# A change to a kernel

A Trainium2 kernel in raw Bass. Each change is traced through the code before it is run; then its result is given, and at the end why.

## The inputs

From the reference program:

~~~python
kernel_name = 'mk_seq_preln_d2_jaxref_r8_25da86'
~~~

The reference program's inputs, by name, type and shape:

~~~text
L0_attn_x: float32 [4, 512, 256]
L0_attn_Wq: float32 [256, 256]
L0_attn_bq: float32 [256]
L0_attn_Wk: float32 [256, 256]
L0_attn_bk: float32 [256]
L0_attn_Wv: float32 [256, 256]
L0_attn_bv: float32 [256]
L0_attn_Wo: float32 [256, 256]
L0_attn_bo: float32 [256]
L0_ffn_gate_w: float32 [16, 256]
L0_ffn_W1: float32 [16, 176, 256]
L0_ffn_W2: float32 [16, 256, 176]
L0_ffn_W3: float32 [16, 176, 256]
L0_ffn_Ws1: float32 [352, 256]
L0_ffn_Ws2: float32 [256, 352]
L0_ffn_Ws3: float32 [352, 256]
L1_attn_Wq: float32 [256, 256]
L1_attn_bq: float32 [256]
L1_attn_Wk: float32 [64, 256]
L1_attn_bk: float32 [64]
L1_attn_Wv: float32 [64, 256]
L1_attn_bv: float32 [64]
L1_attn_Wo: float32 [256, 256]
L1_attn_bo: float32 [256]
L1_ffn_gate_w: float32 [256, 64]
L1_ffn_bias: float32 [64]
L1_ffn_w_gate: float32 [64, 256, 96]
L1_ffn_w_up: float32 [64, 256, 96]
L1_ffn_w_down: float32 [64, 96, 256]
L1_ffn_ws_gate: float32 [256, 96]
L1_ffn_ws_up: float32 [256, 96]
L1_ffn_ws_down: float32 [96, 256]
~~~

## The kernel

This version passes the check below. Parts that the changes do not touch are left out, as marked.

~~~python
from contextlib import ExitStack
import concourse.bass as bass
import numpy as np
from concourse import mybir
ALU = mybir.AluOpType
ACT = mybir.ActivationFunctionType
AX = mybir.AxisListType
# ... lines 8 to 13 stand in the diff
B, S, H = 4, 512, 256
T = B * S
NT = T // P
TB = S // P
KH = H // P
HQ = 4
HB = 16
# ... lines 21 to 26 stand in the diff
    def __init__(self, name, d, nq, nkv, causal, scale, pairs):
        self.name, self.d, self.nq, self.nkv, self.causal, self.scale, self.pairs = (
            name, d, nq, nkv, causal, scale, pairs)
        self.rows = len(pairs) * d
        self.blocks = B * nq // HB
        self.groups = self.blocks * HB // HQ
# ... lines 33 to 37 left out
def runs(parts):
    out = []
    for n, p in enumerate(parts):
# ... lines 41 to 61 left out
def layernorm_statistics(nc, c, tag):
    with ExitStack() as ctx:
# ... lines 64 to 73 left out
        def _(dve):
            with dve.Fori(0, NT) as t:
                nc.vector.bn_stats(stats[:, ds(t * 6, 6)], c["resid"][:, ds(t * H, H)]).then_inc(stats_done, 1)
# ... lines 77 to 80 left out
            nc.vector.tensor_scalar(var[:, :], mean_var[:, :, 1], 1e-5, None, ALU.add).then_inc(var_done, 1)
# ... lines 82 to 84 left out
            nc.vector.tensor_tensor(work[:, :], c["rstd"][:, :], c["rstd"][:, :], ALU.mult).then_inc(step_done, 1)
            dve.wait_ge(step_done, 2)
            nc.vector.tensor_tensor(work[:, :], work[:, :], var[:, :], ALU.mult).then_inc(step_done, 1)
            dve.wait_ge(step_done, 3)
            nc.vector.tensor_scalar(work[:, :], work[:, :], -0.5, 1.5, ALU.mult, ALU.add).then_inc(step_done, 1)
            dve.wait_ge(step_done, 4)
            nc.vector.tensor_tensor(c["rstd"][:, :], c["rstd"][:, :], work[:, :], ALU.mult).then_inc(step_done, 1)
# ... lines 92 to 95 left out
def load_constants(nc, c, d):
    with ExitStack() as ctx:
# ... lines 98 to 101 left out
        def _(sp):
# ... lines 103 to 107 left out
            sp.wait_ge(loaded, 16 * (B + 2))
        @block.vector
        def _(dve):
            dve.wait_ge(loaded, 16 * (B + 2))
            nc.vector.tensor_copy(c["masks"][:, :, :], masks[:, :, :])
def project(nc, c, d, L):
# ... lines 114 to 118 left out
    NF = KH + KT
    with ExitStack() as ctx:
        def sb(name, shape, dt=F32):
            return ctx.enter_context(nc.sbuf_tensor(f"{name}_{n}", shape, dt))
        def sem(name):
            return semaphore(nc, c, f"{name}_{n}")
# ... lines 125 to 130 left out
        xnt = sb("xnt", [P, KH, S])
        qk = sb("qk", [P, NF, S])
        rest = sb("rest", [P, NF, S])
        parts = sb("parts", [P, 3, NF, S], BF16)
# ... lines 135 to 138 left out
        weights_in, xn_ready, t_ready, xnt_ready, qk_ready, v_ready = (
            sem(x) for x in ("weights_in", "xn_ready", "t_ready", "xnt_ready", "qk_ready", "v_ready"))
        qk_biased, rope_swapped, rope_cos, rope_sin, roped = (
            sem(x) for x in ("qk_biased", "rope_swapped", "rope_cos", "rope_sin", "roped"))
        part0, rest1, part1, part2, v_out, parts_stored, v_stored, ones_set = (
            sem(x) for x in ("part0", "rest1", "part1", "part2", "v_out", "parts_stored", "v_stored", "ones_set"))
        dve_passed = sem("dve_passed")
# ... lines 146 to 152 left out
        def _(sp):
# ... lines 154 to 164 left out
            with sp.Fori(0, B) as b:
# ... lines 166 to 171 left out
                for part, ready in ((0, part0), (1, part1), (2, part2)):
                    sp.wait_ge(ready, b + 1)
                    qd, kd = d[f"{n}_qd"], d[f"{n}_kd"]
                    for m in range(KH):
                        h8 = P // L.d
                        blk = b if rope else b * 2 + m
                        dst = qd[part, ds(blk, 1), :, (m * h8 if rope else 0):(m + 1) * h8 if rope else HB, :]
                        sp.dma_start(dst.rearrange("o e h t -> (o h) e t"), parts[:, part, m, :]).then_inc(
                            parts_stored, 16)
                    for m in range(k_stores):
                        if rope:
                            dst, src = kd[part, ds(b, 1), :, m * 8:(m + 1) * 8, :], parts[:, part, KH + m, :]
                        else:
                            dst, src = kd[part, ds(b * 2 + m, 1)], parts[m * 32:(m + 1) * 32, part, KH, :]
# ... lines 186 to 298 left out
def attend(nc, c, d, L):
    n = L.name
    G, U = L.groups, 4
# ... lines 302 to 306 left out
    with ExitStack() as ctx:
        def sb(name, shape, dt=F32):
            return ctx.enter_context(nc.sbuf_tensor(f"{name}_{n}", shape, dt))
        def sem(name):
            return semaphore(nc, c, f"{name}_{n}")
# ... lines 312 to 323 left out
        loaded = [sem(f"loaded{u}") for u in range(U)]
        fill_set = sem("fill_set")
        ones_set, pool_passed = sem("ones_set_k"), sem("pool_passed")
        max_scores, max_taken = sem("max_scores"), sem("max_taken")
        neg0, neg_r1, neg1, neg_split = sem("neg0"), sem("neg_r1"), sem("neg1"), sem("neg_split")
        turned, neg_stored, neg_loaded = sem("turned"), sem("neg_stored"), sem("neg_loaded")
        scores, exps, values_used, mixed_copied, mixed_stored = (
            sem("scores"), sem("exps"), sem("values_used"), sem("mixed_copied"), sem("mixed_stored"))
# ... lines 332 to 341 left out
        def _(sp):
            sp.wait_ge(ones_set, 3 * U)
            def load(i, u):
                for part, at, count in q_runs:
                    src = d[f"{n}_qd"][part, ds(i, 1), :, u * HQ:(u + 1) * HQ, :].rearrange(
                        "o e h t -> o e (h t)").to_broadcast([count, L.d, HQ * S])
                    sp.dma_start(q[u][at * L.d:(at + count) * L.d, :, :].rearrange("p h t -> p (h t)"),
                                 src).then_inc(loaded[u], 16)
                w = L.kv_of_group
                for at, count in k_climbs:
                    src = d[f"{n}_kd"][0:count, ds(i, 1), :, u * w:(u + 1) * w, :].rearrange(
                        "c o e h t -> (o c) e (h t)")
                    sp.dma_start(k[u][at * L.d:(at + count) * L.d, :], src).then_inc(loaded[u], 16)
                sp.dma_start(v[u][:, :, :], d[f"{n}_vd"][ds(i * U + u, 1)].rearrange(
                    "o (t p) w -> p (o t) w", p=P)).then_inc(loaded[u], 16)
            def negated(g, u):
# ... lines 358 to 361 left out
                for part in range(3):
                    c0 = part % 2 * HQ * TB
                    sp.dma_start(q[u][M_ROW + part:M_ROW + part + 1, :, :].rearrange(
                        "o h (t b e) -> o (h t) b e", b=TB, e=QUAD), blocks[part // 2, c0:c0 + HQ * TB]).then_inc(
# ... lines 366 to 379 left out
        def _(pool):
# ... lines 381 to 386 left out
            def step(pool, i, u, known):
                g = i * U + u
                if known > 1:
                    pool.wait_ge(mixed_copied, g - 1)
                    pool.wait_ge(mixed_stored, (g - 2) * 16)
                    pool.sem_inc(pool_passed, 1)
                    pool.dma_start(d[f"{n}_od"][ds((g - 2) * P, P), :], mixed[:, u % 2, :]).then_inc(mixed_stored, 16)
# ... lines 394 to 398 left out
            pool.wait_ge(mixed_stored, 16 * G)
        @block.vector
        def _(dve):
            def split(g, s, part, known):
                if part == 0:
                    dve.wait_ge(max_taken, (g + 1) * 16)
                    nc.vector.tensor_scalar(neg_parts[:, s, 0, :], row_max[:, s, :], -1.0, None, ALU.mult).then_inc(
                        neg0, 1)
                if part == 1:
                    dve.wait_ge(neg0, g + 1)
                    nc.vector.scalar_tensor_tensor(neg_rest[:, s, :], row_max[:, s, :], -1.0, neg_parts[:, s, 0, :],
                                                   ALU.mult, ALU.subtract).then_inc(neg_r1, 1)
                if part == 2:
                    dve.wait_ge(neg_r1, g + 1)
                    nc.vector.tensor_copy(neg_parts[:, s, 1, :], neg_rest[:, s, :]).then_inc(neg1, 1)
                if part == 3:
                    dve.wait_ge(neg1, g + 1)
                    nc.vector.tensor_tensor(neg_parts[:, s, 2, :], neg_rest[:, s, :], neg_parts[:, s, 1, :],
                                            ALU.subtract).then_inc(neg_split, 1)
                if part == 4:
                    dve.wait_ge(neg_split, g + 1)
                    if known > 1:
                        dve.wait_ge(neg_stored, (g - 1) * 16)
                    nc.vector.transpose(neg_turned[:, s, :],
                                        neg_parts[:, s, :, :].rearrange("p c n -> p (c n)")).then_inc(turned, 1)
            def step(dve, i, u, known):
                g = i * U + u
                s, first = u % 2, u * HQ * TB
                for t in range(TB):
                    for h in range(HQ):
                        x = t * HQ + h
                        dve.wait_ge(max_scores, g * 16 + x + 1)
                        width = (t + 1) * P if L.causal else S
# ... lines 432 to 444 stand in the diff
                act.wait_ge(values_used, (g + 1) * TB)
                if not isinstance(g, int) or g > 1:
                    act.wait_ge(mixed_stored, (g - 1) * 16)
                nc.scalar.copy(mixed[:, s, :], ps_o[:, :]).then_inc(mixed_copied, 1)
            def step(act, i, u, known):
                g = i * U + u
                for x in range(8):
# ... lines 452 to 454 left out
                    if known > 0 and pair == 0:
# ... lines 456 to 458 left out
                    if x == 2 and known > 0:
                        copy_mixed(g - 1, (u + 1) % 2)
            body_of_groups(act, step)
            copy_mixed(G - 1, (G - 1) % 2)
# ... lines 463 to 525 left out
def join(nc, c, d, L):
    n = L.name
    with ExitStack() as ctx:
        def sb(name, shape, dt=F32):
            return ctx.enter_context(nc.sbuf_tensor(f"{name}_{n}", shape, dt))
        def sem(name):
            return semaphore(nc, c, f"{name}_{n}")
# ... lines 533 to 535 left out
        ps_y = ctx.enter_context(nc.psum_tensor(f"ps_y_{n}", [P, 2, TB, H], F32))
        wo_in, biased = sem("wo_in"), sem("biased")
        rows_in = [sem("rows_in0"), sem("rows_in1")]
        inverted, divided, projected, added = sem("inverted"), sem("divided"), sem("projected"), sem("added")
# ... lines 540 to 553 left out
        def _(pool):
            with pool.Fori(0, NT) as t:
                nc.gpsimd.tensor_tensor(c["resid"][:, ds(t * H, H)], c["resid"][:, ds(t * H, H)], c["bo"][:, :],
                                        ALU.add).then_inc(biased, 1)
        @block.vector
        def _(dve):
            dve.wait_ge(biased, NT)
            def add(b):
                dve.wait_ge(projected, b + 1)
                r = c["resid"][:, b * TB * H:(b + 1) * TB * H]
                nc.vector.tensor_tensor(r, r, ps_y[:, b % 2, :, :].rearrange("p t f -> p (t f)"),
                                        ALU.add).then_inc(added, 1)
            for b in range(B):
# ... lines 567 to 569 left out
                nc.vector.tensor_tensor(num[:, b % 2, :, :], num[:, b % 2, :, :], den[:, b % 2, :, :],
                                        ALU.mult).then_inc(divided, 1)
# ... lines 572 to 575 left out
        def _(pe):
            pe.wait_ge(wo_in, 16)
            for b in range(B):
                pe.wait_ge(divided, b + 1)
                if b >= 2:
                    pe.wait_ge(added, b - 1)
                for t in range(TB):
                    for m in range(KH):
                        op = nc.tensor.matmul(ps_y[:, b % 2, t, :], num[:, b % 2, m, t * P:(t + 1) * P], wo[:, m, :],
                                              start=m == 0, stop=m == KH - 1)
                op.then_inc(projected, 1)
def normalised_rows(nc, c, d, n, experts):
    shared = n == "l1"
    F = 96
    with ExitStack() as ctx:
        def sb(name, shape, dt=F32):
            return ctx.enter_context(nc.sbuf_tensor(f"{name}_{n}f", shape, dt))
        def sem(name):
# ... lines 594 to 600 stand in the diff
            sem(x) for x in ("weights_in", "xn_ready", "t_ready", "xnt_ready", "l_ready", "l_out", "rows_kept",
                             "rows_used"))
        if shared:
            wsg, wsu, wsd = sb("wsg", [P, KH, F]), sb("wsu", [P, KH, F]), sb("wsd", [F, H])
            gate, hidden = sb("gate", [F, S]), sb("hidden", [F, S])
            ps_g = ctx.enter_context(nc.psum_tensor("ps_g_sh", [P, 2, S], F32))
# ... lines 607 to 613 stand in the diff
        def _(sp):
            sp.dma_start(wr[:, :, :], d[f"{n}_router"]).then_inc(weights_in, 16)
            if shared:
                sp.dma_start(wsg[:, :, :], d["l1_wsg"]).then_inc(weights_in, 16)
                sp.dma_start(wsu[:, :, :], d["l1_wsu"]).then_inc(weights_in, 16)
                sp.dma_start(wsd[:, :], d["l1_wsd"]).then_inc(weights_in, 16)
                with sp.Fori(0, B // 2) as b2:
                    for half in range(2):
                        sp.wait_ge(xn_ready, b2 * 2 + half + 1)
                        sp.dma_start(d["xn_d"][ds((b2 * 2 + half) * S, S), :].rearrange("(t p) f -> p t f", p=P),
                                     xn[:, half, :, :]).then_inc(rows_kept, 16)
                        sp.wait_ge(rows_kept, (b2 * 2 + half + 1) * 16)
                        sp.sem_inc(sp_passed, 1)
        @block.tensor
        def _(pe):
            pe.wait_ge(weights_in, 16 * n_weights)
            with pe.Fori(0, B // 2) as b2:
                for half in range(2):
                    b = b2 * 2 + half
                    pe.wait_ge(xn_ready, b + 1)
                    pe.wait_ge(xnt_ready, b)
# ... lines 635 to 639 left out
                    pe.wait_ge(xnt_ready, b + 1)
                    if shared:
# ... lines 642 to 646 left out
                        op.then_inc(up_ready, 1)
                    pe.wait_ge(l_out, b)
                    for t in range(TB):
                        for k in range(KH):
                            op = nc.tensor.matmul(ps_l[:, t, :], xnt[:, k, t * P:(t + 1) * P], wr[:, k, :],
                                                  start=k == 0, stop=k == KH - 1)
                    op.then_inc(l_ready, 1)
                    if shared:
                        pe.wait_ge(hidden_ready, b + 1)
                        pe.wait_ge(y_added, b)
                        for t in range(TB):
                            op = nc.tensor.matmul(ps_y[:, t, :], hidden[:, t * P:(t + 1) * P], wsd[:, :],
# ... lines 659 to 661 left out
        def _(act):
            with act.Fori(0, B) as b:
                act.wait_ge(t_ready, b + 1)
                act.wait_ge(l_ready, b)
                act.wait_ge(rows_used, b)
                nc.scalar.copy(xnt[:, :, :], ps_t[:, :, :]).then_inc(xnt_ready, 1)
                if shared:
# ... lines 669 to 674 stand in the diff
        @block.gpsimd
        def _(pool):
            with pool.Fori(0, B) as b:
                pool.wait_ge(xnt_ready, b + 1)
# ... lines 679 to 687 stand in the diff
                dve.wait_ge(t_ready, b2 * 2)
                if shared:
                    dve.wait_ge(rows_kept, b2 * 32)
                for half in range(2):
                    for t in range(TB):
                        at = b2 * (2 * TB) + (half * TB + t)
                        op = nc.vector.tensor_scalar(
# ... lines 695 to 700 stand in the diff
                        dve.wait_ge(gated, b + 1)
                        dve.wait_ge(y_ready, b)
                        nc.vector.tensor_tensor(hidden[:, :], gate[:, :], ps_g[0:F, 1, :], ALU.mult).then_inc(
                            hidden_ready, 1)
                        dve.wait_ge(y_ready, b + 1)
                        r = c["resid"][:, ds(b * (TB * H), TB * H)]
                        nc.vector.tensor_tensor(r, r, ps_y[:, :, :].rearrange("p t f -> p (t f)"),
                                                ALU.add).then_inc(y_added, 1)
def chosen_groups(nc, dve, step, gs, ge, gt, lower, keep, G, take):
    a = gs[:, :, :].unsqueeze(3).to_broadcast([P, NT, G, G])
    b = gs[:, :, :].unsqueeze(2).to_broadcast([P, NT, G, G])
    low = lower.unsqueeze(1).to_broadcast([P, NT, G, G])
    step(nc.vector.tensor_tensor(ge, b, a, ALU.is_ge))
    step(nc.vector.tensor_tensor(gt, b, a, ALU.is_gt))
    step(nc.vector.tensor_tensor(ge, ge, low, ALU.mult))
# ... lines 716 to 721 stand in the diff
    ER = 32
# ... lines 723 to 729 stand in the diff
        with ExitStack() as ctx:
            def sb(name, shape, dt=F32):
                return ctx.enter_context(nc.sbuf_tensor(f"{name}_r0", shape, dt))
            logit = c["logits"][:, :].rearrange("p (t e) -> p t e", e=E)
            key, sig = sb("key", [P, NT, E]), sb("sig", [P, NT, E])
            gs, keep = sb("gs", [P, NT, G]), sb("keep", [P, NT, G])
            ge, gt = sb("ge", [P, NT, G, G]), sb("gt", [P, NT, G, G])
            best, place = sb("best", [P, NT, 8]), sb("place", [P, NT, 8], U32)
# ... lines 738 to 743 left out
            low, numbers = sb("low", [P, G, G]), sb("numbers", [P, E])
            ps_w = ctx.enter_context(nc.psum_tensor("ps_w", [3 * ER, T], F32))
# ... lines 746 to 750 left out
            def _(sp):
                sp.dma_start(low[:, :, :], d["lower4"]).then_inc(tables_in, 16)
# ... lines 753 to 759 left out
            def _(dve):
# ... lines 761 to 799 left out
                step(nc.vector.tensor_tensor(rest[:, :, :], weight[:, :, :], wparts[:, :, 0, :], ALU.subtract))
                step(nc.vector.tensor_copy(wparts[:, :, 1, :], rest[:, :, :]))
                nc.vector.tensor_tensor(wparts[:, :, 2, :], rest[:, :, :], wparts[:, :, 1, :],
                                        ALU.subtract).then_inc(split_done, 1)
            @block.tensor
            def _(pe):
                pe.wait_ge(split_done, 1)
                for t in range(NT):
                    op = nc.tensor.matmul(ps_w[:, t * P:(t + 1) * P], wparts[:, t, :, :].rearrange("p c e -> p (c e)"),
                                          c["masks"][:, 0, :], start=True, stop=True)
                op.then_inc(turned, 1)
        with ExitStack() as ctx:
            def sb(name, shape, dt=F32):
                return ctx.enter_context(nc.sbuf_tensor(f"{name}_e0", shape, dt))
            def sem(name):
# ... lines 815 to 922 stand in the diff
    PAIRS = E // 2
    SCALE = 2.5
    with ExitStack() as outer:
        def sbo(name, shape, dt=F32):
            return outer.enter_context(nc.sbuf_tensor(name, shape, dt))
        c["logits"] = sbo("logits1", [P, NT * E])
        normalised_rows(nc, c, d, "l1", E)
        gather_at = sbo("gather_at", [P, PAIRS], I32)
        scatter_at = sbo("scatter_at", [P, PAIRS], I32)
        wk = sbo("wk", [P, NT, K])
        with ExitStack() as ctx:
            def sb(name, shape, dt=F32):
                return ctx.enter_context(nc.sbuf_tensor(f"{name}_r1", shape, dt))
            logit = c["logits"][:, :].rearrange("p (t e) -> p t e", e=E)
            bias, numbers = sb("bias", [P, E]), sb("numbers", [P, E])
            low, pnum, tnum = sb("low", [P, G, G]), sb("pnum", [P, 1]), sb("tnum", [P, NT])
# ... lines 939 to 942 left out
            best, place = sb("best", [P, NT, 8]), sb("place", [P, NT, 8], U32)
# ... lines 944 to 946 left out
            before = sb("before", [P, NT, E], BF16)
# ... lines 948 to 960 left out
            def _(sp):
                sp.dma_start(low[:, :, :], d["lower8"]).then_inc(tables_in, 16)
# ... lines 963 to 972 left out
            def _(dve):
# ... lines 974 to 992 left out
                def spread(x):
# ... lines 994 to 1062 left out
                for half in range(2):
                    rows = slice(half * SLOTS, (half + 1) * SLOTS)
# ... lines 1065 to 1084 left out
def expert_pairs(nc, c, d, gather_at, scatter_at):
    PAIRS, SLOTS, F, U = 32, 64, 96, 4
    with ExitStack() as ctx:
        def sb(name, shape, dt=F32):
            return ctx.enter_context(nc.sbuf_tensor(f"{name}_p1", shape, dt))
        def sem(name):
            return semaphore(nc, c, f"{name}_p1")
# ... lines 1092 to 1095 left out
        rows = [sb(f"rows{u}", [P, H]) for u in range(U)]
        rows_t = sb("rows_t", [P, 2, KH, P])
        gate, hidden, hidden_t = sb("gate", [P, 2, F]), sb("hidden", [P, 2, F]), sb("hidden_t", [F, 2, P])
# ... lines 1099 to 1103 left out
        w_in = [sem(f"w_in{u}") for u in range(U)]
# ... lines 1105 to 1107 left out
        x_turned, x_copied, up_done, gated, hidden_done, h_turned, h_copied, down_done, result_done = (
# ... lines 1109 to 1124 left out
        def _(sp):
            def load(i, u):
                sp.dma_start(w_up[u][:, :, :, :], d["l1_w_up"][ds(i * U + u, 1)].rearrange(
                    "o p a k f -> (o p) a k f")).then_inc(w_in[u], 16)
                sp.dma_start(w_down[u][:, :, :], d["l1_w_down"][ds(i * U + u, 1)].rearrange(
                    "o p a f -> (o p) a f")).then_inc(w_in[u], 16)
# ... lines 1131 to 1172 left out
        def _(pe):
            def one(i, u, j, known):
# ... lines 1175 to 1182 left out
                if j == 1:
                    pe.wait_ge(x_copied, n + 1)
                    pe.wait_ge(w_in[u], (i + 1) * 32)
# ... lines 1186 to 1193 left out
                if j == 2:
# ... lines 1195 to 1197 left out
                    nc.tensor.transpose(ps_t[s][:, :], hidden[:, s, :], c["ident"][:, :]).then_inc(h_turned, 1)
                if j == 3:
# ... lines 1200 to 1206 left out
                    op.then_inc(down_done, 1)
            steps(pe, one, 3)
        @block.scalar
        def _(act):
            def one(i, u, j, known):
                n, s = i * U + u, u % 2
                if j == 0:
# ... lines 1214 to 1216 left out
                    nc.scalar.copy(rows_t[:, s, :, :], ps_x[s][:, :, :]).then_inc(x_copied, 1)
                if j == 1:
# ... lines 1219 to 1221 left out
                    nc.scalar.activation(gate[:, s, :], ps_h[s][:, 0:F], ACT.Silu).then_inc(gated, 1)
            steps(act, one, 1)
        @block.vector
        def _(dve):
            def one(i, u, j, known):
                n, s = i * U + u, u % 2
                if j == 0:
                    dve.wait_ge(gated, n + 1)
                    if known >= 2:
                        dve.wait_ge(h_turned, n - 1)
                    nc.vector.tensor_tensor(hidden[:, s, :], gate[:, s, :], ps_h[s][:, F:2 * F], ALU.mult).then_inc(
                        hidden_done, 1)
                if j == 1:
                    dve.wait_ge(h_turned, n + 1)
                    if known >= 2:
                        dve.wait_ge(down_done, n - 1)
                    nc.vector.tensor_copy(hidden_t[:, s, :], ps_t[s][:, :]).then_inc(h_copied, 1)
                if j == 2:
                    dve.wait_ge(down_done, n + 1)
# ... lines 1241 to 1244 left out
def combine(nc, c, d, wk):
    K = 6
    with ExitStack() as ctx:
# ... lines 1248 to 1254 left out
        def _(sp):
            def load(t, r):
                sp.dma_start(y[:, r, :, :].rearrange("p k f -> p (k f)"),
                             d["y6_d"][ds(t * (P * K), P * K), :].rearrange("(p k) f -> p (k f)", k=K)).then_inc(
                    y_in[r], 16)
# ... lines 1260 to 1266 left out
        def _(dve):
            with dve.Fori(0, NT // R) as i:
                for r in range(R):
                    dve.wait_ge(y_in[r], (i + 1) * 16)
                    for k in range(K):
                        x = c["resid"][:, ds((i * R + r) * H, H)]
                        nc.vector.scalar_tensor_tensor(
                            x, y[:, r, k, :], wk[:, :, :].rearrange("p t k -> p (t k)")[:, ds((i * R + r) * K + k, 1)],
                            x, ALU.mult, ALU.add).then_inc(y_added, 1)
                        dve.wait_ge(y_added, (i * R + r) * K + (k + 1))
        @block.scalar
        def _(act):
            with act.Fori(0, NT) as t:
                act.wait_ge(y_added, (t + 1) * K)
                act.dma_start(d["out"][ds(t * P, P), :], c["resid"][:, ds(t * H, H)]).then_inc(stored, 16)
            act.wait_ge(stored, 16 * NT)
def build(nc, d, upto=99):
    for L in (L0, L1):
        d[f"{L.name}_qd"] = nc.dram_tensor(f"{L.name}_qd", [3, L.blocks, L.d, HB, S], BF16, kind="Internal").ap()
        d[f"{L.name}_kd"] = nc.dram_tensor(f"{L.name}_kd", [3, L.blocks, L.d, L.kv_of_block, S], BF16,
                                           kind="Internal").ap()
        d[f"{L.name}_vd"] = nc.dram_tensor(f"{L.name}_vd", [L.groups, S, L.vw], F32, kind="Internal").ap()
        d[f"{L.name}_od"] = nc.dram_tensor(f"{L.name}_od", [L.groups * P, S], F32, kind="Internal").ap()
    d["xn_d"] = nc.dram_tensor("xn_d", [T, H], F32, kind="Internal").ap()
    d["y6_d"] = nc.dram_tensor("y6_d", [T * 6, H], F32, kind="Internal").ap()
    d["neg_d"] = nc.dram_tensor("neg_d", [4, P, 4 * HQ * TB], BF16, kind="Internal").ap()
    with ExitStack() as ctx:
        def sb(name, shape, dt=F32):
            return ctx.enter_context(nc.sbuf_tensor(name, shape, dt))
        c = {
# ... lines 1297 to 1303 stand in the diff
            project(nc, c, d, L)
            attend(nc, c, d, L)
            join(nc, c, d, L)
            if L is L0:
                if upto < 1: break
                layernorm_statistics(nc, c, "f0")
# ... lines 1310 to 1318 left out
def store_residual(nc, c, d):
    with ExitStack() as ctx:
# ... lines 1321 to 1323 left out
        def _(sp):
            for b in range(B):
                sp.dma_start(d["out"][b * S:(b + 1) * S, :].rearrange("(t p) f -> p t f", p=P),
                             c["resid"][:, b * TB * H:(b + 1) * TB * H].rearrange("p (t f) -> p t f", f=H)).then_inc(
                    stored, 16)
            sp.wait_ge(stored, 16 * B)
def shape_constants():
    half = L0.d // 2
# ... lines 1332 to 1345 left out
    spread = np.zeros((3, 32, 25 * P), np.float32)
# ... lines 1347 to 1350 left out
    return {"cos": cos, "sin": sin, "masks": masks, "ident": np.eye(P, dtype=np.float32),
            "spread": spread.reshape(96, 25 * P), "lower4": lower(4), "lower8": lower(8),
            "numbers": np.broadcast_to(np.arange(64, dtype=np.float32), (P, 64)).copy(),
            "pnum": np.arange(P, dtype=np.float32)[:, None]}
def lay_out(inputs):
    a = {k: np.asarray(v) for k, v in inputs.items()}
    def columns(w):
        return np.ascontiguousarray(w.T.reshape(-1, P, w.shape[0]).transpose(1, 0, 2))
    out = {"x": a["L0_attn_x"].reshape(T, H)}
    for L in (L0, L1):
        for w in "qkvo":
            out[f"{L.name}_w{w}"] = columns(a[f"L{L.name[1]}_attn_W{w}"])
            b = a[f"L{L.name[1]}_attn_b{w}"]
            out[f"{L.name}_b{w}"] = np.ascontiguousarray(b.reshape(-1, min(P, b.size)).T) if w in "qk" else b
    out["l0_router"] = columns(a["L0_ffn_gate_w"])
    out["l1_router"] = np.ascontiguousarray(a["L1_ffn_gate_w"].reshape(KH, P, 64).transpose(1, 0, 2))
    out["l1_bias"] = a["L1_ffn_bias"]
# ... lines 1368 to 1376 stand in the diff
    for dst, w in (("l1_wsg", "L1_ffn_ws_gate"), ("l1_wsu", "L1_ffn_ws_up")):
        out[dst] = np.ascontiguousarray(a[w].reshape(KH, P, 96).transpose(1, 0, 2))
    out["l1_wsd"] = a["L1_ffn_ws_down"]
    out.update(shape_constants())
    return out
def kernel(**inputs):
# ... lines 1383 to 1386 left out
    for name, a in lay_out(inputs).items():
        a = np.ascontiguousarray(a)
        arrays[f"in_{name}"] = a
        d[name] = nc.dram_tensor(f"in_{name}", a.shape, mybir.dt.from_np(a.dtype), kind="ExternalInput").ap()
    d["out"] = nc.dram_tensor("out_0", [T, H], F32, kind="ExternalOutput").ap()
# ... lines 1392 to 1394 left out
~~~

## The check

Each version is built for the chip and then run in the instruction-level simulator with its race detector on. The run must end, and the outputs must be finite and agree with the reference within bounds. A version can fail by a data race, a semaphore race, a deadlock, NaN or inf, wrong values, a read of memory that it has not written, or a refusal by the build. The simulator fills memory that was never written with NaN and refuses most reads of bytes that still belong to an earlier tile.

## Change 1, to the kernel above

~~~diff
--- before.py
+++ after.py
@@ -8,6 +8,7 @@
 F32 = mybir.dt.float32
 BF16 = mybir.dt.bfloat16
 I32 = mybir.dt.int32
+F32R = mybir.dt.float32r
 U32 = mybir.dt.uint32
 ds = bass.ds
 P = 128
@@ -21,6 +22,7 @@
 QUAD = 32
 M_ROW = 96
 NEG = -1.0e30
+HIGH_BITS = -(1 << 12)
 PAIRS_L0 = [(0, 0), (0, 1), (0, 2), (1, 0), (1, 1), (2, 0)]
 PAIRS_L1 = [(i, j) for i in range(3) for j in range(3)]
 class Layer:
@@ -432,13 +434,11 @@
                         nc.vector.tensor_reduce(row_max[:, s, h * TB + t:h * TB + t + 1],
                                                 ps_max[:, (first + x) % 3, 0:width], AX.X, ALU.max).then_inc(
                             max_taken, 1)
-                        if known > 0 and 1 <= x <= 5:
-                            split(g - 1, 1 - s, x - 1, known - 1)
+                for part in range(5):
+                    split(g, s, part, known)
             nc.vector.memset(neg_parts[:, :, 3, :], 0.0).then_inc(fill_set, 1)
             dve.wait_ge(fill_set, 1)
             body_of_groups(dve, step)
-            for part in range(5):
-                split(G - 1, 1, part, G - 1)
         @block.scalar
         def _(act):
             def copy_mixed(g, s):
@@ -594,7 +594,7 @@
             return semaphore(nc, c, f"{name}_{n}f")
         wr = sb("wr", [P, KH, experts])
         xn = sb("xn", [P, 2, TB, H])
-        xnt = sb("xnt", [P, KH, S])
+        xnt, xnt_cut = sb("xnt", [P, KH, S]), sb("xnt_cut", [P, KH, S])
         ps_t = ctx.enter_context(nc.psum_tensor(f"ps_t_{n}f", [P, KH, S], F32))
         ps_l = ctx.enter_context(nc.psum_tensor(f"ps_l_{n}f", [P, TB, experts], F32))
         weights_in, xn_ready, t_ready, xnt_ready, l_ready, l_out, rows_kept, rows_used = (
@@ -607,7 +607,7 @@
             ps_y = ctx.enter_context(nc.psum_tensor("ps_y_sh", [P, TB, H], F32))
             up_ready, gated, hidden_ready, y_ready, y_added = (
                 sem(x) for x in ("up_ready", "gated", "hidden_ready", "y_ready", "y_added"))
-        sp_passed = sem("sp_passed")
+        sp_passed, cut_done, high_kept = sem("sp_passed"), sem("cut_done"), sem("high_kept")
         n_weights = 1 + 3 * shared
         block = ctx.enter_context(nc.Block())
         @block.sync
@@ -669,6 +669,9 @@
                     act.wait_ge(up_ready, b + 1)
                     act.wait_ge(hidden_ready, b)
                     nc.scalar.activation(gate[:, :], ps_g[0:F, 0, :], ACT.Silu).then_inc(gated, 1)
+                if not shared:
+                    act.wait_ge(cut_done, b + 1)
+                    nc.scalar.copy(c["xh"][:, :, ds(b * S, S)], xnt_cut[:, :, :]).then_inc(high_kept, 1)
                 act.wait_ge(l_ready, b + 1)
                 nc.scalar.copy(c["logits"][:, ds(b * (TB * experts), TB * experts)],
                                ps_l[:, :, :].rearrange("p t e -> p (t e)")).then_inc(l_out, 1)
@@ -679,9 +682,9 @@
                 if shared:
                     nc.gpsimd.nop().then_inc(rows_used, 1)
                 else:
-                    for k in range(KH):
-                        op = nc.gpsimd.tensor_copy(c["xnt"][:, k, ds(b * S, S)], xnt[:, k, :])
-                    op.then_inc(rows_used, 1)
+                    pool.wait_ge(cut_done, b + 1)
+                    nc.gpsimd.tensor_tensor(c["xl"][:, :, ds(b * S, S)], xnt[:, :, :], xnt_cut[:, :, :],
+                                            ALU.subtract).then_inc(rows_used, 1)
         @block.vector
         def _(dve):
             with dve.Fori(0, B // 2) as b2:
@@ -695,6 +698,11 @@
                             xn[:, half, t, :], c["resid"][:, ds(at * H, H)], c["mean_var"][:, ds(at * 2, 1)],
                             c["rstd"][:, ds(at, 1)], ALU.subtract, ALU.mult)
                     op.then_inc(xn_ready, 1)
+                if not shared:
+                    for half in range(2):
+                        b = b2 * 2 + half
+                        dve.wait_ge(xnt_ready, b + 1)
+                        cut_bits(nc, xnt_cut[:, :, :], xnt[:, :, :]).then_inc(cut_done, 1)
                 if shared:
                     for half in range(2):
                         b = b2 * 2 + half
@@ -716,6 +724,8 @@
     step(nc.vector.tensor_tensor(gt, gt, ge, ALU.max))
     step(nc.vector.tensor_reduce(keep, gt, AX.X, ALU.add))
     step(nc.vector.tensor_scalar(keep, keep, float(take), NEG, ALU.is_ge, ALU.mult))
+def cut_bits(nc, out, x):
+    return nc.vector.tensor_scalar(out.bitcast(I32), x.bitcast(I32), HIGH_BITS, None, ALU.bitwise_and)
 def dense_experts(nc, c, d):
     E, G, TOPG, K, I = 16, 4, 2, 4, 176
     FT = c["FT"]
@@ -723,7 +733,7 @@
     with ExitStack() as outer:
         def sbo(name, shape, dt=F32):
             return outer.enter_context(nc.sbuf_tensor(name, shape, dt))
-        c["xnt"] = sbo("xnt_all", [P, KH, T])
+        c["xh"], c["xl"] = sbo("xh", [P, KH, T], F32R), sbo("xl", [P, KH, T], F32R)
         c["logits"] = sbo("logits0", [P, NT * E])
         normalised_rows(nc, c, d, "l0", E)
         weights_t = sbo("weights_t", [3 * ER, T], BF16)
@@ -815,108 +825,176 @@
                 return semaphore(nc, c, f"{name}_e0")
             NW = 5
             FW = FT // NW
-            w1, w3 = sb("w1", [P, FT, KH, P]), sb("w3", [P, FT, KH, P])
-            w2 = sb("w2", [P, FT, H])
+            STEPS = B * FW
+            parts = ("w1", "w3", "w2")
+            w_raw = {part: sb(f"{part}_raw", [P, FW * H]) for part in parts}
+            w_cut = {part: sb(f"{part}_cut", [P, FW * H]) for part in parts}
+            w_low = {part: sb(f"{part}_low", [P, 2, FW * H], F32R) for part in parts}
+            w_high = {part: sb(f"{part}_high", [P, 2, FW * H], F32R) for part in parts}
             spread = sb("spread", [3 * ER, FT * P], BF16)
             spread_f = sb("spread_f", [3 * ER, P * FW])
-            gate, hidden = sb("gate", [P, 2, S]), sb("hidden", [P, 2, S])
-            hidden_w = sb("hidden_w", [P, 2, S])
+            gate, product, hidden = sb("gate", [P, 2, S]), sb("product", [P, 2, S]), sb("hidden", [P, 2, S])
+            hidden_cut = sb("hidden_cut", [P, 2, S])
+            hidden_high, hidden_low = sb("hidden_high", [P, 2, S], F32R), sb("hidden_low", [P, 2, S], F32R)
             zero = sb("zero", [P, 6 * H])
             ps_g = ctx.enter_context(nc.psum_tensor("ps_g_e0", [P, 2, S], F32))
             ps_u = ctx.enter_context(nc.psum_tensor("ps_u_e0", [P, 2, S], F32))
             ps_w = ctx.enter_context(nc.psum_tensor("ps_w_e0", [P, 2, S], F32))
             ps_y = ctx.enter_context(nc.psum_tensor("ps_y_e0", [P, TB, H], F32))
-            w_in = [sem(f"w_in{i}") for i in range(NW)]
+            w_in, cut_done, high_ready, low_ready, sp_passed = (
+                sem("w_in"), sem("cut_done"), sem("high_ready"), sem("low_ready"), sem("sp_passed"))
             spread_in, spread_cast, zero_set, zeros_out = (
                 sem("spread_in"), sem("spread_cast"), sem("zero_set"), sem("zeros_out"))
-            up_ready, gated, multiplied, weighted, down_done, added = (
-                sem("up_ready"), sem("gated"), sem("multiplied"), sem("weighted"), sem("down_done"), sem("added"))
+            up_ready, gated, multiplied, weighted, hidden_cut_done, hidden_high_done, hidden_low_done = (
+                sem(x) for x in ("up_ready", "gated", "multiplied", "weighted", "hidden_cut_done",
+                                 "hidden_high_done", "hidden_low_done"))
+            down_done, added = sem("down_done"), sem("added")
+            FREE = 2
+            FREE_Y = 1
+            CUT_AT = (7, 12, 17)
             block = ctx.enter_context(nc.Block())
+            def over_groups(eng, group):
+                with eng.Fori(0, NW // 2) as i:
+                    group(i * 2, 0, False)
+                    group(i * 2 + 1, 1, False)
+                group(NW - 1, 0, True)
             @block.sync
             def _(sp):
-                for i in range(NW):
-                    f = slice(i * FW, (i + 1) * FW)
-                    sp.dma_start(w1[:, f, :, :], d["l0_w1"][:, f]).then_inc(w_in[i], 16)
-                    sp.dma_start(w3[:, f, :, :], d["l0_w3"][:, f]).then_inc(w_in[i], 16)
-                    sp.dma_start(w2[:, f, :], d["l0_w2"][:, f]).then_inc(w_in[i], 16)
+                def load(g):
+                    for part in parts:
+                        sp.dma_start(w_raw[part][:, :], d[f"l0_{part}"][:, ds(g * (FW * H), FW * H)]).then_inc(w_in, 16)
+                load(0)
                 sp.wait_ge(zero_set, 1)
                 for t in range(NT):
                     sp.dma_start(d["y6_d"][t * P * 6:(t + 1) * P * 6, :].rearrange("(p k) f -> p (k f)", k=6),
                                  zero[:, :]).then_inc(zeros_out, 16)
+                def group(g, s, last):
+                    if not last:
+                        sp.wait_ge(low_ready, (g + 1) * 3)
+                        sp.sem_inc(sp_passed, 1)
+                        load(g + 1)
+                over_groups(sp, group)
                 sp.wait_ge(zeros_out, 16 * NT)
             @block.gpsimd
             def _(pool):
                 nc.gpsimd.memset(zero[:, :], 0.0).then_inc(zero_set, 1)
-                for i in range(NW):
-                    pool.wait_ge(spread_cast, i)
-                    pool.dma_start(spread_f[:, :], d["spread"][:, i * FW * P:(i + 1) * FW * P]).then_inc(spread_in, 16)
-                    pool.wait_ge(spread_in, 16 * (i + 1))
-                    nc.gpsimd.tensor_copy(spread[:, i * FW * P:(i + 1) * FW * P], spread_f[:, :]).then_inc(
+                for g in range(NW):
+                    if g:
+                        pool.wait_ge(spread_cast, g)
+                    pool.dma_start(spread_f[:, :], d["spread"][:, g * FW * P:(g + 1) * FW * P]).then_inc(spread_in, 16)
+                    pool.wait_ge(spread_in, 16 * (g + 1))
+                    nc.gpsimd.tensor_copy(spread[:, g * FW * P:(g + 1) * FW * P], spread_f[:, :]).then_inc(
                         spread_cast, 1)
-            def place(f):
-                return f % 2
+                    for n, part in enumerate(parts):
+                        pool.wait_ge(cut_done, 3 * g + n + 1)
+                        nc.gpsimd.tensor_tensor(w_low[part][:, g % 2, :], w_raw[part][:, :], w_cut[part][:, :],
+                                                ALU.subtract).then_inc(low_ready, 1)
             @block.tensor
             def _(pe):
-                def up(cc, f):
-                    s = f % 2
-                    if isinstance(cc, int):
-                        if f % FW == 0:
-                            pe.wait_ge(w_in[f // FW], 48)
-                            pe.wait_ge(spread_cast, f // FW + 1)
-                    n = cc * FT + f
-                    if not isinstance(cc, int) or cc > 0 or f >= 1:
-                        pe.wait_ge(weighted, n - 1 if f else n)
-                    for ps, w in ((ps_g, w1), (ps_u, w3)):
+                pe.sem_inc(down_done, FREE)
+                def up(g, s, n):
+                    cc, f, p = n // FW, n % FW, n % 2
+                    rows = slice(cc * S, (cc + 1) * S)
+                    if n == 0:
+                        pe.wait_ge(low_ready, (g + 1) * 3)
+                        pe.wait_ge(high_ready, (g + 1) * 3)
+                        pe.wait_ge(spread_cast, g + 1)
+                    pe.wait_ge(weighted, g * STEPS + (n + 1))
+                    for ps, part in ((ps_g, "w1"), (ps_u, "w3")):
                         for k in range(KH):
-                            op = nc.tensor.matmul(ps[:, s, :], w[:, f, k, :], c["xnt"][:, k, ds(cc * S, S)],
-                                                  start=k == 0, stop=k == KH - 1)
-                    op = nc.tensor.matmul(ps_w[:, s, :], spread[:, f * P:(f + 1) * P],
-                                          weights_t[:, ds(cc * S, S)], start=True, stop=True)
-                    op.then_inc(up_ready, 1)
-                def down(cc, f):
-                    pe.wait_ge(weighted, cc * FT + f + 1)
-                    if f == 0 and (not isinstance(cc, int) or cc > 0):
-                        pe.wait_ge(added, cc)
+                            col = slice(f * H + k * P, f * H + (k + 1) * P)
+                            high, low = w_high[part][:, s, col], w_low[part][:, s, col]
+                            for m, (w, x) in enumerate(((high, c["xh"]), (high, c["xl"]), (low, c["xh"]))):
+                                nc.tensor.matmul(ps[:, p, :], w, x[:, k, rows], start=k == m == 0,
+                                                 stop=k == KH - 1 and m == 2)
+                    nc.tensor.matmul(ps_w[:, p, :], spread[:, ds(g * (FW * P) + f * P, P)],
+                                     weights_t[:, rows], start=True, stop=True).then_inc(up_ready, 1)
+                def down(g, s, n):
+                    f, p = n % FW, n % 2
+                    pe.wait_ge(hidden_high_done, g * STEPS + (n + 1))
+                    pe.wait_ge(hidden_low_done, g * STEPS + (n + 1))
+                    if f == 0:
+                        pe.wait_ge(added, g * B + (n // FW + FREE_Y))
                     for t in range(TB):
-                        op = nc.tensor.matmul(ps_y[:, t, :], hidden_w[:, f % 2, t * P:(t + 1) * P], w2[:, f, :],
-                                              start=f == 0 and t % 2 == 0, stop=f == FT - 1, skip_group_check=True)
+                        tok = slice(t * P, (t + 1) * P)
+                        high, low = hidden_high[:, p, tok], hidden_low[:, p, tok]
+                        for m, (h, w) in enumerate(((high, w_high), (high, w_low), (low, w_high))):
+                            op = nc.tensor.matmul(ps_y[:, t, :], h, w["w2"][:, s, f * H:(f + 1) * H],
+                                                  start=f == m == t % 2 == 0, stop=f == FW - 1 and m == 2,
+                                                  skip_group_check=True)
                     op.then_inc(down_done, 1)
-                def row(cc):
-                    for f in range(FT):
-                        up(cc, f)
-                        if f:
-                            down(cc, f - 1)
-                    down(cc, FT - 1)
-                row(0)
-                with pe.Fori(1, B) as cc:
-                    row(cc)
+                def group(g, s, last):
+                    for n in range(STEPS):
+                        if n + 2 < STEPS:
+                            up(g, s, n + 2)
+                        elif not last:
+                            up(g + 1, 1 - s, n + 2 - STEPS)
+                        down(g, s, n)
+                up(0, 0, 0)
+                up(0, 0, 1)
+                over_groups(pe, group)
             @block.scalar
             def _(act):
-                with act.Fori(0, B) as cc:
-                    for f in range(FT):
-                        n = cc * FT + f
-                        act.wait_ge(up_ready, n + 1)
-                        if f:
-                            act.wait_ge(multiplied, n - 1)
-                        else:
-                            act.wait_ge(multiplied, n)
-                        nc.scalar.activation(gate[:, f % 2, :], ps_g[:, f % 2, :], ACT.Silu).then_inc(gated, 1)
+                def group(g, s, last):
+                    for n in range(STEPS):
+                        act.wait_ge(up_ready, g * STEPS + (n + 1))
+                        act.wait_ge(multiplied, g * STEPS + (n + 1))
+                        nc.scalar.activation(gate[:, n % 2, :], ps_g[:, n % 2, :], ACT.Silu).then_inc(gated, 1)
+                        act.wait_ge(hidden_cut_done, g * STEPS + (n + 1))
+                        act.wait_ge(down_done, g * STEPS + (n + 1))
+                        nc.scalar.copy(hidden_high[:, n % 2, :], hidden_cut[:, n % 2, :]).then_inc(hidden_high_done, 1)
+                        if n in CUT_AT and not last:
+                            high(g + 1, 1 - s, CUT_AT.index(n))
+                def high(g, s, part):
+                    act.wait_ge(cut_done, g * 3 + (part + 1))
+                    nc.scalar.copy(w_high[parts[part]][:, s, :], w_cut[parts[part]][:, :]).then_inc(high_ready, 1)
+                for part in range(3):
+                    high(0, 0, part)
+                over_groups(act, group)
             @block.vector
             def _(dve):
-                with dve.Fori(0, B) as cc:
-                    for f in range(FT):
-                        n, s = cc * FT + f, f % 2
-                        dve.wait_ge(gated, n + 1)
-                        nc.vector.tensor_tensor(hidden[:, s, :], gate[:, s, :], ps_u[:, s, :], ALU.mult).then_inc(
-                            multiplied, 1)
-                        dve.wait_ge(multiplied, n + 1)
-                        dve.wait_ge(down_done, n - 1 if f else n)
-                        nc.vector.tensor_tensor(hidden_w[:, s, :], hidden[:, s, :], ps_w[:, s, :],
-                                                ALU.mult).then_inc(weighted, 1)
-                    dve.wait_ge(down_done, (cc + 1) * FT)
-                    r = c["resid"][:, ds(cc * (TB * H), TB * H)]
-                    nc.vector.tensor_tensor(r, r, ps_y[:, :, :].rearrange("p t f -> p (t f)"), ALU.add).then_inc(
-                        added, 1)
+                dve.sem_inc(multiplied, FREE)
+                dve.sem_inc(weighted, FREE)
+                dve.sem_inc(added, FREE_Y)
+                def cut(g, s, part):
+                    name = parts[part]
+                    if part == 0:
+                        dve.wait_ge(w_in, (g + 1) * 48)
+                    if not (isinstance(g, int) and g == 0):
+                        dve.wait_ge(high_ready, g * 3)
+                    cut_bits(nc, w_cut[name][:, :], w_raw[name][:, :]).then_inc(cut_done, 1)
+                def hide(g, n):
+                    p, done = n % 2, g * STEPS + (n + 1)
+                    dve.wait_ge(gated, done)
+                    nc.vector.tensor_tensor(product[:, p, :], gate[:, p, :], ps_u[:, p, :], ALU.mult).then_inc(
+                        multiplied, 1)
+                    dve.wait_ge(multiplied, g * STEPS + (n + 1 + FREE))
+                    nc.vector.tensor_tensor(hidden[:, p, :], product[:, p, :], ps_w[:, p, :], ALU.mult).then_inc(
+                        weighted, 1)
+                    dve.wait_ge(weighted, g * STEPS + (n + 1 + FREE))
+                    dve.wait_ge(down_done, done)
+                    cut_bits(nc, hidden_cut[:, p, :], hidden[:, p, :]).then_inc(hidden_cut_done, 1)
+                    dve.wait_ge(hidden_cut_done, done)
+                    nc.vector.tensor_tensor(hidden_low[:, p, :], hidden[:, p, :], hidden_cut[:, p, :],
+                                            ALU.subtract).then_inc(hidden_low_done, 1)
+                def group(g, s, last):
+                    for n in range(STEPS):
+                        cc, f = n // FW, n % FW
+                        if n + 1 < STEPS:
+                            hide(g, n + 1)
+                        elif not last:
+                            hide(g + 1, 0)
+                        if f == FW - 1:
+                            dve.wait_ge(down_done, g * STEPS + (n + 1 + FREE))
+                            r = c["resid"][:, cc * TB * H:(cc + 1) * TB * H]
+                            nc.vector.tensor_tensor(r, r, ps_y[:, :, :].rearrange("p t f -> p (t f)"),
+                                                    ALU.add).then_inc(added, 1)
+                        if n in CUT_AT and not last:
+                            cut(g + 1, 1 - s, CUT_AT.index(n))
+                for part in range(3):
+                    cut(0, 0, part)
+                hide(0, 0)
+                over_groups(dve, group)
 def sparse_experts(nc, c, d):
     E, G, TOPG, K, F = 64, 8, 4, 6, 96
     CAP, SLOTS = 2 * (256 * K // E), 64
@@ -1297,7 +1375,7 @@
             "semaphores": [], "resid": sb("resid_f32", [P, NT * H]), "mean_var": sb("mean_var", [P, NT * 2]), "rstd": sb("rstd", [P, NT]),
             "masks": sb("masks_bf16", [P, 5, P], BF16), "ident": sb("ident_f32", [P, P]), "bo": sb("bo", [P, H]),
         }
-        c["FT"] = d["l0_w2"].shape[1]
+        c["FT"] = d["l0_w2"].shape[1] // H
         load_constants(nc, c, d)
         for L in (L0, L1):
             layernorm_statistics(nc, c, f"a{L.name}")
@@ -1368,9 +1446,9 @@
     pad = np.zeros((25 * P - 18 * 176, H), np.float32)
     for dst, w, ws in (("l0_w1", "L0_ffn_W1", "L0_ffn_Ws1"), ("l0_w3", "L0_ffn_W3", "L0_ffn_Ws3")):
         x = np.concatenate([a[w].reshape(-1, H), a[ws], pad])
-        out[dst] = np.ascontiguousarray(x.reshape(25, P, KH, P).transpose(3, 0, 2, 1))
+        out[dst] = np.ascontiguousarray(x.reshape(25, P, KH, P).transpose(3, 0, 2, 1)).reshape(P, 25 * H)
     x = np.concatenate([a["L0_ffn_W2"].transpose(0, 2, 1).reshape(-1, H), a["L0_ffn_Ws2"].T, pad])
-    out["l0_w2"] = np.ascontiguousarray(x.reshape(25, P, H).transpose(1, 0, 2))
+    out["l0_w2"] = np.ascontiguousarray(x.reshape(25, P, H).transpose(1, 0, 2)).reshape(P, 25 * H)
     gu = np.concatenate([a["L1_ffn_w_gate"], a["L1_ffn_w_up"]], -1)
     out["l1_w_up"] = np.ascontiguousarray(gu.reshape(32, 2, KH, P, 192).transpose(0, 3, 1, 2, 4))
     out["l1_w_down"] = np.ascontiguousarray(a["L1_ffn_w_down"].reshape(32, 2, 96, H).transpose(0, 2, 1, 3))
~~~

### Trace

1. The diff, hunk by hunk:
   - `F32R` and `HIGH_BITS` are added.
   - `attend`: DVE's five `split` parts move from group g-1 interleaved to the end of group g, and the trailing split goes.
   - `normalised_rows`: gains `xnt_cut`, `cut_done` and `high_kept`. DVE cuts, ACT copies to `c["xh"]`, Pool subtracts into `c["xl"]`.
   - `cut_bits` is a new helper.
   - `dense_experts`: new weight buffers (raw, cut, low, high), hidden splits, one `w_in`, credits `FREE`/`FREE_Y`, `CUT_AT`, and rewritten streams for all five engines.
   - `FT` and the host layouts become flat.

2. `attend`: is `split` fed in time? Part 0 waits `max_taken` at `(g + 1) * 16`. All 16 reductions of group g precede it on DVE, so the value is reached without another engine. With `known > 1`, part 4 waits `neg_stored` at `(g - 1) * 16`, which is group g-2's store under the same two slots `s`. The last group's split now lies in the loop, so removing the tail loses none. The PE side is left out.

3. Host layout: `l0_w1` becomes `[P, 25 * H]` and was `[P, 25, KH, P]`, with KH*P = 256 = H. `d["l0_w2"].shape[1] // H` gives 25, FW = 5, and each load takes 1280 columns. In `up`, `f * H + k * P` picks the same weights as before. Values agree.

4. `normalised_rows`, batch b: ACT copies `xnt`, DVE waits `xnt_ready` at b+1 and cuts, ACT waits `cut_done` and copies the cut, and Pool waits the same count and subtracts. Can DVE overwrite `xnt_cut` for b+1 while Pool still reads it? DVE needs `xnt_ready` b+2, and ACT's copy of b+1 first passes `act.wait_ge(rows_used, b)` with the next b, thus Pool's subtraction. ACT's own read of `xnt_cut` lies before it in its FIFO. PE's half 0 needs only `xn_ready`, which DVE raises before its waits. No cycle here.

5. Space. In float32 bytes per partition, `xh` and `xl` are 16 KiB each; the raw and cut weights are 5 KiB × 6 = 30 KiB; low and high are 10 KiB × 6 = 60 KiB; the six hidden-type buffers are 24 KiB. With `resid` at 16 KiB, `spread`, `spread_f`, `zero`, `weights_t` and small constants the sum is near 186 KiB, against about 208 usable by the Trainium skill's SBUF page. PSUM: `ps_g`, `ps_u`, `ps_w`, `ps_y` take two banks each, eight in all. The new matmul operands are `F32R` pairs written by ACT, Pool or DVE before use. The Trainium skill does not settle the builder's view of the int32 mask immediate; its Vector pages describe raw-bit mode as passing a 32-bit pattern.

6. Initial steps of `dense_experts`. SP runs `load(0)`, raising `w_in` to 48. DVE runs `cut(0, 0, 0..2)`, so `cut_done` = 3. ACT runs `high(0, 0, part)` with waits 1, 2, 3, so `high_ready` = 3. Pool raises `low_ready` to 3 and `spread_cast` to 1. PE's `up(0,0,0)` and `up(0,0,1)` wait `weighted` at 1 and 2, covered by the credit of 2. Start clears.

7. A middle trip, n = 3 in group 0. PE: `up(5)`... corrected: iteration n issues `up(n + 2)`, waiting `weighted` n+3, that is hidden step n done, then `down(n)`. DVE's iteration n does `hide(n + 1)`, waiting `gated` n+2. ACT's iteration n waits `up_ready` n+1, activates, waits `hidden_cut_done` n+1 and `down_done` n+1 (downs through n-2), and copies. `hidden_cut[p]` is rewritten two steps later only after `down_done` covers the down that needed ACT's copy. The ordinary steps advance with DVE one step ahead in its own program.

8. At n = 4, DVE waits `down_done` 7, which is downs 0 to 4 plus credit 2. PE's `down(4)` comes after `up(6)`, which needs hidden step 4; that is done. `added` becomes 2, and PE's `down(5)` waits 1 + 1 = 2. Passes.

9. n = 7, the first member of `CUT_AT`. Does ACT's `high` meet DVE's `cut` in a consistent order? ACT at n = 7 activates step 7, so `gated` = 8, copies `hidden_high`, then runs `high(1, 1, 0)`, whose first line is `act.wait_ge(cut_done, g * 3 + (part + 1))`, i.e. `cut_done` >= 4. Only three cuts have been made, those of step 6.

10. Who makes the fourth? DVE's `cut(g + 1, 1 - s, CUT_AT.index(n))` stands at the end of DVE's iteration n = 7. That iteration opens with `hide(g, n + 1)`, i.e. `hide(0, 8)`, whose first line is `dve.wait_ge(gated, done)` with done = 9. The ninth `gated` comes from ACT's activation at n = 8, behind ACT's blocked wait from step 9. Could a credit break this? `FREE` is added to `multiplied`, `weighted` and `down_done` only; `gated` and `cut_done` get none. Within this context `cut_done` is raised by `cut_bits` in `cut` alone; the `cut_done` of `normalised_rows` carries another suffix.

11. So ACT waits for `cut_done` 4 from DVE while DVE waits for `gated` 9 from ACT. Both queues are strict FIFO by the Trainium skill's PSUM page, so neither can pass its wait. The state does not depend on timing: step 7 lets both engines reach it on every schedule. PE then stops as well, since `up(10)` needs `weighted` 11, which is hidden step 8.

12. Remaining places, briefly. `w_cut` reuse is ordered against ACT by `high_ready` and against Pool by SP's `low_ready` wait before `load(g + 1)`. `w_low` and `w_high` slots alternate, and DVE's n = 4 wait on `down_done` covers the previous group's matmuls before a new cut. `ps_y` starts its group only at f = m = 0 with even t, once per bank. None of these gives an earlier fault.

13. Weighing: the circular wait at n = 7 of group 0 is certain on every schedule. A build refusal over the mask immediate or the `F32R` operands is possible but not supported by a printed line. The forecast is a deadlock in `dense_experts`, between ACT's `high(1, 1, 0)` and DVE's `hide(0, 8)`.

Verdict before the run: it deadlocks (chance of passing: 3 in 100).

### Result

The version deadlocked.

~~~text
DeadlockException: Deadlock detected!
simulate(): machine quiescent with 36 timeline(s) still parked — deadlock:
  core 0 I-4312: parked on SemWait { wait: SyncWait { sync_type: semaphore, id: 181, ant_name: Some("low_ready_e0"), wait_mode: sem_ge_reg, wait_value: None, wait_reg: Some("SP_tmp_4309") }, receive_overhead_ns: 0 }
  core 0 I-4340: parked on SemWait { wait: SyncWait { sync_type: semaphore, id: 179, ant_name: Some("cut_done_e0"), wait_mode: sem_ge_imm, wait_value: Some(4), wait_reg: None }, receive_overhead_ns: 35 }
  core 0 I-4703: parked on SemWait { wait: SyncWait { sync_type: semaphore, id: 190, ant_name: Some("weighted_e0"), wait_mode: sem_ge_reg, wait_value: None, wait_reg: Some("PE_tmp_4700") }, receive_overhead_ns: 29 }
[cut]
~~~

## Trying a fix

Steps 9 to 11 found it: I-4340, parked on `cut_done_e0` at 4, is ACT's `high(1, 1, 0)`. I-4703 is PE awaiting `weighted_e0`. The message is cut before any DVE line. ACT must take each cut one step later, at all three `CUT_AT` entries.

~~~diff
--- before.py
+++ after.py
@@ -944,6 +944,6 @@
                         act.wait_ge(down_done, g * STEPS + (n + 1))
                         nc.scalar.copy(hidden_high[:, n % 2, :], hidden_cut[:, n % 2, :]).then_inc(hidden_high_done, 1)
-                        if n in CUT_AT and not last:
-                            high(g + 1, 1 - s, CUT_AT.index(n))
+                        if n - 1 in CUT_AT and not last:
+                            high(g + 1, 1 - s, CUT_AT.index(n - 1))
                 def high(g, s, part):
                     act.wait_ge(cut_done, g * 3 + (part + 1))
~~~

ACT now raises the ninth `gated` before it waits for the fourth cut, so `hide(0, 8)` and then `cut` can run. The last conversion falls at n = 18; it needs downs only through 16, while PE waits for `high_ready` after down 17, so no new circle forms. Slots stay guarded by the wait at n = 4. Later code has not yet run, and wrong values or a race there remain possible. Chance of passing: 82 in 100.

The patched version passed the check.

The run confirms that the cycle is gone and that nothing behind it fails the check; it was not run on a chip. "I-4340 ... is ACT's `high(1, 1, 0)`" is false: ACT's `g` there is a loop value, but that wait is `sem_ge_imm`, which fits Pool's at `g = 1`, a victim. The printed lines thus show neither ACT's wait nor DVE's; the cycle is read from the code, and the patch, which moves only ACT's conversions, bears it out. "ACT must" is too strong: by the code, `cut` before `hide` also serves. The patch cures, giving up one step of slack before PE's `high_ready` wait.

## Why change 1 failed

A side job handed over at a shared index is safe only if the consumer's wait stands behind every increment of the consumer's own that the producer needs, directly or through other engines, to reach its side of the job. The rule follows from the code and the strict FIFO queues. Before the change, ACT's activation waited only for `up_ready` and `multiplied`, and no cut existed to be exchanged. A chip would hang too (not run).

The trace in hindsight. The forecast before the first run was right; steps 9 to 11 decided it, and their numbers recount. Step 4 is false in "PE's half 0 needs only `xn_ready`": the code also has `pe.wait_ge(xnt_ready, b)`, which asks for 2 at b = 2. ACT's copies for b = 0 and 1 supply that, so no cycle follows. Step 4's "which DVE raises before its waits" holds only for the `xnt_ready` waits: `dve.wait_ge(t_ready, b2 * 2)` stands before the `xn_ready` increments. Step 2 rests partly on left-out store lines, as it says for PE. The doubts over the int32 mask and the `F32R` operands are settled for the build and simulator by the patched version, which keeps both; that settles nothing about a chip.

To carry over. When one engine runs a step ahead of another in a software pipeline, and a side job is handed between them at a shared step index, check that the consumer's wait comes after every increment of its own on which the producer's path to that job depends.
